# A change to a kernel

A Trainium2 kernel in Tile for eight cores. Each change is traced through the code before it is run; then its result is given, and at the end why.

## The inputs

From the reference program:

~~~python
kernel_name = 'mk_seq_preln_d1_jaxref_r4_2655cb'
~~~

The reference program's inputs, by name, type and shape, before any split over the cores:

~~~text
L0_attn_x: bfloat16 [8, 1024, 256]
L0_attn_W_dt: bfloat16 [256, 256]
L0_attn_b_dt: bfloat16 [256]
L0_attn_W_B: bfloat16 [8, 256]
L0_attn_W_C: bfloat16 [8, 256]
L0_attn_A_log: bfloat16 [256, 8]
L0_attn_D_param: bfloat16 [256]
L0_ffn_gate_w: bfloat16 [15, 256]
L0_ffn_fc1_w: bfloat16 [15, 512, 256]
L0_ffn_fc1_b: bfloat16 [15, 512]
L0_ffn_geglu_mult: bfloat16 [15, 256]
L0_ffn_fc2_w: bfloat16 [15, 256, 256]
L0_ffn_fc2_b: bfloat16 [15, 256]
L0_ffn_s_fc1_w: bfloat16 [1024, 256]
L0_ffn_s_fc1_b: bfloat16 [1024]
L0_ffn_s_geglu_mult: bfloat16 [512]
L0_ffn_s_fc2_w: bfloat16 [256, 512]
L0_ffn_s_fc2_b: bfloat16 [256]
~~~

## The kernel

This version passes the check below.

~~~python
import concourse.tile as tile
from concourse import mybir
from concourse import bass
from concourse.masks import make_identity, make_upper_triangular
from contextlib import ExitStack
AF = mybir.ActivationFunctionType
OP = mybir.AluOpType
F32 = mybir.dt.float32
BF = mybir.dt.bfloat16
AX = mybir.AxisListType
L, D, N, E, F, FS = 1024, 256, 8, 15, 256, 512
NT = L // 128
CH = [(0, 256), (256, 256), (512, 256), (768, 128), (896, 128)]
LD = [(0, 256), (256, 256), (512, 256), (768, 256)]
GRP = [0, 0, 1, 1]
CAP = [160, 128]
GTOK = [512, 384]
NCH = len(CH)
def input_shard_spec():
    return {"L0_attn_x": (("core_a", "core_b", "hbm"), None, None)}
def kernel(tc, ins, outs):
    nc = tc.nc
    out = outs[0]
    ins = {k: (v[:, :, :] if len(v.shape) == 3 else v[:, :] if len(v.shape) == 2 else v[:]) for k, v in ins.items()}
    x = ins["L0_attn_x"]
    with ExitStack() as es:
        cp = es.enter_context(tc.sbuf_pool(name="const", bufs=1))
        sm = es.enter_context(tc.sbuf_pool(name="small", bufs=4))
        rt = es.enter_context(tc.sbuf_pool(name="route", bufs=2))
        ps = es.enter_context(tc.psum_pool(name="psmm", bufs=4))
        pa = es.enter_context(tc.psum_pool(name="psacc", bufs=2))
        p2 = es.enter_context(tc.psum_pool(name="pssm", bufs=1))
        dr = es.enter_context(tc.tile_pool(name="dram", bufs=1, space=bass.MemoryType.DRAM))
        pl_ = es.enter_context(tc.psum_pool(name="pstl", bufs=1))
        wk = es.enter_context(tc.sbuf_pool(name="wk", bufs=2))
        nc.scalar.preload_act_table_set("softplus")
        xs = cp.tile([128, NT, D], BF, name="xs")
        for g in range(2):
            js = slice(g * 4, (g + 1) * 4)
            nc.sync.dma_start(out=xs[:, js], in_=x[0, g * 512:(g + 1) * 512].rearrange("(j p) d -> p j d", p=128))
        wbc = cp.tile([32, D], BF, name="wbc")
        wdt = cp.tile([128, 2, D], BF, name="wdt")
        ve = cp.tile([4, 128], BF, name="ve")
        alog = cp.tile([128, 2, N], BF, name="alog")
        nc.scalar.dma_start(out=wdt[:], in_=ins["L0_attn_W_dt"].rearrange("(h p) d -> p h d", p=128))
        nc.scalar.dma_start(out=wbc[0:8, :], in_=ins["L0_attn_W_B"])
        nc.scalar.dma_start(out=wbc[8:16, :], in_=ins["L0_attn_W_C"])
        nc.scalar.dma_start(out=wbc[16:31, :], in_=ins["L0_ffn_gate_w"])
        nc.scalar.dma_start(out=ve[0:2, :], in_=ins["L0_attn_b_dt"].rearrange("(h p) -> h p", p=128))
        nc.scalar.dma_start(out=ve[2:4, :], in_=ins["L0_attn_D_param"].rearrange("(h p) -> h p", p=128))
        nc.scalar.dma_start(out=alog[:], in_=ins["L0_attn_A_log"].rearrange("(h p) n -> p h n", p=128))
        ident = cp.tile([128, 128], BF, name="ident")
        make_identity(nc, ident[:])
        tri = cp.tile([128, 128], BF, name="tri")
        make_upper_triangular(nc, tri[:], val=1.0, diag=False)
        ones = cp.tile([128, 128], BF, name="ones")
        nc.gpsimd.memset(ones[:], 1.0)
        mhalf = cp.tile([128, NT], F32, name="mhalf")
        nc.gpsimd.memset(mhalf[:], -0.5)
        c_, r_ = (0.1 + 0.001) / 2, (0.1 - 0.001) / 2
        kt = 0.5 / (r_ + 1e-8)
        cb = cp.tile([128, 1], F32, name="cb")
        nc.gpsimd.memset(cb[:], -c_ * kt)
        ioE = cp.tile([128, E], F32, name="ioE")
        for e in range(E):
            nc.gpsimd.memset(ioE[:, e:e + 1], float(e))
        zt = cp.tile([128, 512], BF, name="zt")
        nc.gpsimd.memset(zt[:], 0.0)
        pwm = ps.tile([128, 512], F32, name="pwm", tag="mm")
        for i in range(14):
            nc.tensor.matmul(pwm[:], lhsT=zt[:, 0:128], rhs=zt[:], start=True, stop=True)
        mv = cp.tile([128, NT, 2], F32, name="mv")
        rstd = cp.tile([128, NT], F32, name="rstd")
        xln = rt.tile([128, NT, D], BF, name="xln", tag="xn", bufs=1)
        xlnT = cp.tile([128, 2, L], BF, name="xlnT")
        wdtT = cp.tile([128, 2, D], BF, name="wdtT")
        wbcT = cp.tile([128, 2, 32], BF, name="wbcT")
        bcT = cp.tile([16, L], BF, name="bcT")
        bcd = dr.tile([16, L], BF, name="bcd")
        dt = cp.tile([128, 2, L], F32, name="dt")
        vf = cp.tile([128, 4], F32, name="vf")
        pt = ps.tile([128, 4], BF, name="pv", tag="mm")
        nc.tensor.transpose(pt[:], ve[:], ident[0:4, 0:4])
        nc.vector.tensor_copy(vf[:], pt[:])
        pt = ps.tile([128, 2, D], BF, name="pt", tag="mm")
        for h in range(2):
            for g in range(2):
                nc.tensor.transpose(pt[:, h, g * 128:(g + 1) * 128], wdt[:, g, h * 128:(h + 1) * 128], ident[:])
        nc.scalar.copy(wdtT[:], pt[:])
        pt = ps.tile([128, 2, 32], BF, name="pt", tag="mm")
        for h in range(2):
            nc.tensor.transpose(pt[:, h, 0:31], wbc[0:31, h * 128:(h + 1) * 128], ident[0:31, 0:31])
        nc.scalar.copy(wbcT[:, :, 0:31], pt[:, :, 0:31])
        sp = None
        for g in range(2):
            js = slice(g * 4, (g + 1) * 4)
            sl = slice(g * 512, (g + 1) * 512)
            for j in range(g * 4, (g + 1) * 4):
                st = sm.tile([128, 6], F32, name="st")
                nc.vector.bn_stats(st[:], xs[:, j, :])
                nc.vector.bn_aggr(mv[:, j, :], st[:])
            nc.vector.tensor_scalar(out=rstd[:, js], in0=mv[:, js, 1], scalar1=1e-5, scalar2=None, op0=OP.add)
            nc.gpsimd.tensor_tensor(out=rstd[:, js], in0=rstd[:, js], in1=mhalf[:, js], op=OP.pow)
            for j in range(g * 4, (g + 1) * 4):
                nc.vector.tensor_scalar(out=xln[:, j, :], in0=xs[:, j, :], scalar1=mv[:, j, 0:1], scalar2=rstd[:, j:j + 1],
                                        op0=OP.subtract, op1=OP.mult)
            pt = ps.tile([128, 2, 512], BF, name="pt", tag="mm")
            for h in range(2):
                for jj in range(4):
                    nc.tensor.transpose(pt[:, h, jj * 128:(jj + 1) * 128], xln[:, g * 4 + jj, h * 128:(h + 1) * 128], ident[:])
            nc.vector.tensor_copy(xlnT[:, 0, sl], pt[:, 0])
            nc.scalar.copy(xlnT[:, 1, sl], pt[:, 1])
            pb = pa.tile([16, 512], F32, name="pb", tag="acc")
            for h in range(2):
                nc.tensor.matmul(pb[:], lhsT=wbcT[:, h, 0:16], rhs=xlnT[:, h, sl], start=h == 0, stop=h == 1)
            nc.vector.tensor_copy(bcT[:, sl], pb[:])
            nc.sync.dma_start(out=bcd[:, sl], in_=bcT[:, sl])
            for h in range(2):
                pz = ps.tile([128, 512], F32, name="pz", tag="mm")
                for k in range(2):
                    nc.tensor.matmul(pz[:], lhsT=wdtT[:, k, h * 128:(h + 1) * 128], rhs=xlnT[:, k, sl], start=k == 0, stop=k == 1)
                sp = nc.scalar.activation(out=dt[:, h, sl], in_=pz[:], func=AF.Softplus, bias=vf[:, h:h + 1])
        As = cp.tile([128, 2, N], F32, name="As")
        Ar = cp.tile([128, 2, N], F32, name="Ar")
        dtx = cp.tile([128, 2, L], BF, name="dtx")
        with tc.issue_after(sp.ins):
            nc.scalar.activation(out=As[:], in_=alog[:], func=AF.Tanh, scale=0.5 / (5.0 + 1e-8))
            nc.scalar.activation(out=As[:], in_=As[:], func=AF.Exp, scale=10.0)
            kA = -0.5 / (8.0 + 1e-8)
            nc.vector.tensor_scalar(out=Ar[:], in0=As[:], scalar1=kA, scalar2=None, op0=OP.mult)
            for g in range(2):
                sl = slice(g * 512, (g + 1) * 512)
                nc.scalar.activation(out=dt[:, :, sl], in_=dt[:, :, sl], func=AF.Tanh, scale=kt, bias=cb[:])
                nc.vector.tensor_scalar(out=dt[:, :, sl], in0=dt[:, :, sl], scalar1=r_ / 0.5, scalar2=c_, op0=OP.mult, op1=OP.add)
                nc.vector.tensor_tensor(out=dtx[:, :, sl], in0=dt[:, :, sl], in1=xlnT[:, :, sl], op=OP.mult)
        dgD = cp.tile([128, 2, 128], BF, name="dgD")
        for h in range(2):
            nc.gpsimd.tensor_scalar(out=dgD[:, h, :], in0=ident[:], scalar1=vf[:, 2 + h:3 + h], scalar2=None, op0=OP.mult)
        def load_bc(c):
            t0, TC = LD[c]
            sl = slice(t0, t0 + TC)
            BB = wk.tile([128, N, TC], BF, name="BB")
            CC = wk.tile([128, N, TC], BF, name="CC")
            nc.sync.dma_start(out=BB[:], in_=bcd[0:8, sl].partition_broadcast(128))
            i = nc.sync.dma_start(out=CC[:], in_=bcd[8:16, sl].partition_broadcast(128))
            return BB, CC, i
        bc = [load_bc(0), load_bc(1)]
        vl = cp.tile([102, 128], BF, name="vl")
        b2 = cp.tile([16, D], BF, name="b2")
        s1T = cp.tile([128, 2, 2 * FS], BF, name="s1T")
        s2T = cp.tile([128, 4, D], BF, name="s2T")
        w1T = cp.tile([128, E, 2, 2 * F], BF, name="w1T")
        w2T = cp.tile([128, E, 2, D], BF, name="w2T")
        xsds, ysds = [], []
        for g in range(2):
            xsds.append(dr.tile([E * CAP[g] + GTOK[g], D], BF, name=f"xsd{g}"))
            ysds.append(dr.tile([E * CAP[g] + GTOK[g], D], BF, name=f"ysd{g}"))
        def zero(g):
            rows = E * CAP[g] // 120 // 2
            return nc.sync.dma_start(out=xsds[g][0:E * CAP[g], :].rearrange("(p j r) d -> p j (r d)", p=120, r=2),
                                     in_=zt[0:120].unsqueeze(1).to_broadcast([120, rows, 512]))
        with tc.issue_after(bc[1][2].ins):
            nc.sync.dma_start(out=vl[0:60, :], in_=ins["L0_ffn_fc1_b"].rearrange("e (q p) -> (e q) p", p=128))
            nc.sync.dma_start(out=vl[60:90, :], in_=ins["L0_ffn_geglu_mult"].rearrange("e (q p) -> (e q) p", p=128))
            nc.sync.dma_start(out=vl[90:98, :], in_=ins["L0_ffn_s_fc1_b"].rearrange("(q p) -> q p", p=128))
            nc.sync.dma_start(out=vl[98:102, :], in_=ins["L0_ffn_s_geglu_mult"].rearrange("(q p) -> q p", p=128))
            nc.sync.dma_start(out=b2[0:15, :], in_=ins["L0_ffn_fc2_b"])
            nc.sync.dma_start(out=b2[15:16, :], in_=ins["L0_ffn_s_fc2_b"].rearrange("(a d) -> a d", a=1))
            zl = zero(0)
            nc.sync.dma_start_transpose(out=s1T[:], in_=ins["L0_ffn_s_fc1_w"])
            nc.sync.dma_start_transpose(out=s2T[:], in_=ins["L0_ffn_s_fc2_w"])
        def weights(e0, e1):
            for e in range(e0, e1):
                nc.sync.dma_start_transpose(out=w1T[:, e], in_=ins["L0_ffn_fc1_w"][e])
                i = nc.sync.dma_start_transpose(out=w2T[:, e], in_=ins["L0_ffn_fc2_w"][e])
            return i
        with tc.issue_after(zl.ins):
            wi = weights(0, 5)
        vlf = cp.tile([128, 102], F32, name="vlf")
        ptv = ps.tile([128, 102], BF, name="ptv", tag="mm")
        nc.tensor.transpose(ptv[:], vl[:], ident[0:102, 0:102])
        nc.vector.tensor_copy(vlf[:], ptv[:])
        x2 = cp.tile([128, NT, D], F32, name="x2")
        xn = rt.tile([128, NT, D], BF, name="xn", bufs=1)
        x2nT = cp.tile([128, 2, L], BF, name="x2nT")
        hprev = [None, None]
        mv2 = cp.tile([128, NT, 2], F32, name="mv2")
        rs2 = cp.tile([128, NT], F32, name="rs2")
        das, dbs, hhs, hcs, pys = {}, {}, {}, {}, {}
        def da(c, h):
            t0, TC = LD[c]
            sl = slice(t0, t0 + TC)
            d = wk.tile([128, N * TC], F32, name="da", bufs=4)
            v = d[:].rearrange("p (s n t) -> p s n t", s=2, n=N) if c == 3 else d[:].rearrange("p (s n t) -> p s n t", s=1, n=N)
            for n in range(N):
                nc.scalar.activation(out=v[:, :, n, :], in_=dt[:, h, sl].rearrange("p (s t) -> p s t", s=v.shape[1]), func=AF.Tanh, scale=Ar[:, h, n:n + 1])
            nc.scalar.activation(out=d[:], in_=d[:], func=AF.Exp, scale=8.0 / 0.5)
            das[c, h] = v
            if c == 3:
                das[4, h] = v[:, 1:2]
        def dbx(c, h):
            t0, TC = LD[c]
            sl = slice(t0, t0 + TC)
            d = wk.tile([128, N * TC], BF, name="db")
            if c == 3:
                v = d[:].rearrange("p (s n t) -> p s n t", s=2, n=N)
                for i in range(2):
                    nc.vector.tensor_tensor(out=v[:, i], in0=bc[c][0][:, :, i * 128:(i + 1) * 128],
                                            in1=dtx[:, h, t0 + i * 128:t0 + (i + 1) * 128].unsqueeze(1).to_broadcast([128, N, 128]), op=OP.mult)
                dbs[4, h] = v[:, 1:2]
            else:
                v = d[:].rearrange("p (s n t) -> p s n t", s=1, n=N)
                nc.vector.tensor_tensor(out=v[:, 0], in0=bc[c][0][:], in1=dtx[:, h, sl].unsqueeze(1).to_broadcast([128, N, TC]), op=OP.mult)
            dbs[c, h] = v
        def scan(c, h):
            TC = CH[c][1]
            a, b = das[c, h][:, 0], dbs[c, h][:, 0]
            if c > 0:
                t8 = sm.tile([128, N], F32, name="t8")
                nc.vector.tensor_tensor(out=t8[:], in0=a[:, :, 0], in1=hprev[h][:], op=OP.mult)
                nc.vector.tensor_tensor(out=b[:, :, 0], in0=b[:, :, 0], in1=t8[:], op=OP.add)
            nc.vector.memset(a[:, :, 0:1], 0.0)
            hh = wk.tile([128, N, TC], BF, name="hh", bufs=2)
            nc.vector.tensor_tensor_scan(out=hh[:].rearrange("p n t -> p (n t)"), data0=a.rearrange("p n t -> p (n t)"),
                                         data1=b.rearrange("p n t -> p (n t)"), initial=0.0, op0=OP.mult, op1=OP.add)
            if c < NCH - 1:
                hl = sm.tile([128, N], BF, name=f"hl{h}")
                nc.vector.tensor_copy(hl[:], hh[:, :, TC - 1])
                hprev[h] = hl
            hhs[c, h] = hh
        def hcm(c, h, eng):
            TC = CH[c][1]
            CC = bc[min(c, 3)][1]
            o = 128 if c == 4 else 0
            hc = wk.tile([128, N, TC], BF, name=f"hc{h}", bufs=1)
            eng.tensor_tensor(out=hc[:], in0=hhs[c, h][:], in1=CC[:, :, o:o + TC], op=OP.mult)
            hcs[c, h] = hc
        def ymm(c):
            t0, TC = CH[c]
            J, j0 = TC // 128, t0 // 128
            py = p2.tile([128, J, D], F32, name="py", tag="sm")
            for jj in range(J):
                j = j0 + jj
                for h in range(2):
                    o = py[:, jj, h * 128:(h + 1) * 128]
                    nc.tensor.matmul(o, lhsT=xlnT[:, h, j * 128:(j + 1) * 128], rhs=dgD[:, h, :], start=True, stop=False)
                    nc.tensor.matmul(o, lhsT=ident[:], rhs=xs[:, j, h * 128:(h + 1) * 128], start=False, stop=False)
                    for n in range(N):
                        nc.tensor.matmul(o, lhsT=hcs[c, h][:, n, jj * 128:(jj + 1) * 128], rhs=ident[:], start=False, stop=n == N - 1)
            nc.scalar.copy(x2[:, j0:j0 + J, :], py[:])
            pys[c] = py
        def bn(c):
            t0, TC = CH[c]
            J, j0 = TC // 128, t0 // 128
            for jj in range(J):
                st = sm.tile([128, 6], F32, name="st")
                nc.vector.bn_stats(st[:], pys[c][:, jj, :])
                nc.vector.bn_aggr(mv2[:, j0 + jj, :], st[:])
            js = slice(j0, j0 + J)
            nc.vector.tensor_scalar(out=rs2[:, js], in0=mv2[:, js, 1], scalar1=1e-5, scalar2=None, op0=OP.add)
            nc.gpsimd.tensor_tensor(out=rs2[:, js], in0=rs2[:, js], in1=mhalf[:, js], op=OP.pow)
        plrs = {}
        def norm(c):
            t0, TC = CH[c]
            J, j0 = TC // 128, t0 // 128
            for jj in range(J):
                j = j0 + jj
                nc.vector.tensor_scalar(out=xn[:, j, :], in0=pys[c][:, jj, :], scalar1=mv2[:, j, 0:1], scalar2=rs2[:, j:j + 1], op0=OP.subtract, op1=OP.mult)
            pt = ps.tile([128, 2, TC], BF, name="pt", tag="mm")
            for jj in range(J):
                for h in range(2):
                    nc.tensor.transpose(pt[:, h, jj * 128:(jj + 1) * 128], xn[:, j0 + jj, h * 128:(h + 1) * 128], ident[:])
            nc.scalar.copy(x2nT[:, :, t0:t0 + TC], pt[:])
            plr = p2.tile([128, 2, J, 16], F32, name="plr", tag="sm")
            plrs[c] = plr
            for jj in range(J):
                j = j0 + jj
                for h in range(2):
                    nc.tensor.matmul(plr[:, 0, jj, 0:E], lhsT=x2nT[:, h, j * 128:(j + 1) * 128], rhs=wbcT[:, h, 16:31], start=h == 0, stop=h == 1)
        mkb = cp.tile([128, NT, E], BF, name="mkb")
        RT = {}
        def route1(c):
            t0, TC = CH[c]
            J, j0 = TC // 128, t0 // 128
            dense = c == NCH - 1
            plr = plrs[c]
            lg = rt.tile([128, J, E], F32, name="lg")
            nc.vector.tensor_copy(lg[:], plr[:, 0, :, 0:E])
            m8 = rt.tile([128, J, 8], F32, name="m8")
            ix = rt.tile([128, J, 8], mybir.dt.uint32, name="ix")
            for jj in range(J):
                nc.vector.max(m8[:, jj, :], lg[:, jj, :])
                nc.vector.max_index(ix[:, jj, :], m8[:, jj, :], lg[:, jj, :])
            ixf = rt.tile([128, J, 3], F32, name="ixf")
            nc.vector.tensor_copy(ixf[:], ix[:, :, 0:3])
            M = rt.tile([128, J, 3, E], F32, name="M")
            sh4 = [128, J, 3, E]
            nc.vector.tensor_tensor(out=M[:], in0=ioE[:].unsqueeze(1).unsqueeze(1).to_broadcast(sh4),
                                    in1=ixf[:].unsqueeze(3).to_broadcast(sh4), op=OP.is_equal)
            mk = rt.tile([128, J, E], F32, name="mk")
            nc.vector.tensor_reduce(out=mk[:], in_=M[:].rearrange("p j k e -> p j e k"), axis=AX.X, op=OP.add)
            RT[c] = dict(lg=lg, m8=m8, M=M, mk=mk)
            if not dense:
                first = CH[GRP.index(GRP[c])][0] // 128
                nc.vector.tensor_copy(mkb[:, j0:j0 + J, :], mk[:])
                for jj in range(J):
                    j = j0 + jj
                    for i in range(first, j):
                        nc.tensor.matmul(plr[:, 1, jj, 0:E], lhsT=ones[:], rhs=mkb[:, i, :], start=i == first, stop=False)
                    nc.tensor.matmul(plr[:, 1, jj, 0:E], lhsT=tri[:], rhs=mkb[:, j, :], start=j == first, stop=True)
        def route2(c):
            t0, TC = CH[c]
            J, j0 = TC // 128, t0 // 128
            g = GRP[c]
            sh4 = [128, J, 3, E]
            sh3 = [128, J, E]
            rk = rt.tile([128, J, E], F32, name="rk")
            nc.vector.scalar_tensor_tensor(out=rk[:], in0=ioE[:].unsqueeze(1).to_broadcast(sh3), scalar=float(CAP[g]), in1=plrs[c][:, 1, :, 0:E], op0=OP.mult, op1=OP.add)
            t4 = rt.tile([128, J, 3, E], F32, name="t4")
            nc.vector.tensor_tensor(out=t4[:], in0=RT[c]["M"][:], in1=rk[:].unsqueeze(2).to_broadcast(sh4), op=OP.mult)
            posf = rt.tile([128, J, 3], F32, name="posf")
            nc.vector.tensor_reduce(out=posf[:], in_=t4[:], axis=AX.X, op=OP.add)
            posu = rt.tile([128, J * 3], mybir.dt.uint32, name="posu", bufs=4)
            nc.vector.tensor_copy(posu[:], posf[:].rearrange("p j k -> p (j k)"))
            RT[c]["posu"] = posu
        def scatter(c):
            t0, TC = CH[c]
            J, j0 = TC // 128, t0 // 128
            g = GRP[c]
            for jj in range(J):
                for k in range(3):
                    i = jj * 3 + k
                    sc = nc.gpsimd.indirect_dma_start(out=xsds[g][:, :], out_offset=bass.IndirectOffsetOnAxis(ap=RT[c]["posu"][:, i:i + 1], axis=0),
                                                      in_=xn[:, j0 + jj, :], in_offset=None).ins
                    tc.declare_no_dep(sc, group=f"sc{g}", reason="the scatters write distinct rows")
                    tc.add_to_no_dep_group(f"sc{g}", sc)
        def route3(c):
            t0, TC = CH[c]
            J, j0 = TC // 128, t0 // 128
            dense = c == NCH - 1
            lg, m8, M, mk = (RT[c][k] for k in ("lg", "m8", "M", "mk"))
            sh4 = [128, J, 3, E]
            sh3 = [128, J, E]
            df = rt.tile([128, J, E], F32, name="df")
            nc.vector.tensor_tensor(out=df[:], in0=lg[:], in1=m8[:, :, 0:1].to_broadcast(sh3), op=OP.subtract)
            ex = rt.tile([128, J, E], F32, name="ex")
            th = rt.tile([128, J, E], F32, name="th")
            nc.scalar.activation(out=th[:], in_=df[:], func=AF.Tanh, scale=0.5)
            dn = rt.tile([128, J, E], F32, name="dn")
            nc.vector.tensor_scalar(out=dn[:], in0=th[:], scalar1=-1.0, scalar2=1.0, op0=OP.mult, op1=OP.add)
            nc.vector.reciprocal(dn[:], dn[:])
            nc.vector.scalar_tensor_tensor(out=ex[:], in0=th[:], scalar=1.0, in1=dn[:], op0=OP.add, op1=OP.mult)
            z = rt.tile([128, J], F32, name="z")
            nc.vector.tensor_reduce(out=z[:], in_=ex[:], axis=AX.X, op=OP.add)
            nc.vector.tensor_tensor(out=ex[:], in0=ex[:], in1=mk[:], op=OP.mult)
            s3 = rt.tile([128, J], F32, name="s3")
            nc.vector.tensor_reduce(out=s3[:], in_=ex[:], axis=AX.X, op=OP.add)
            nc.vector.scalar_tensor_tensor(out=s3[:], in0=z[:], scalar=1e-20, in1=s3[:], op0=OP.mult, op1=OP.add)
            nc.vector.reciprocal(s3[:], s3[:])
            comb = rt.tile([128, J, 16], BF, name="comb")
            nc.vector.memset(comb[:, :, 15:16], 1.0)
            nc.vector.tensor_tensor(out=ex[:], in0=ex[:], in1=s3[:].unsqueeze(2).to_broadcast(sh3), op=OP.mult)
            nc.vector.tensor_copy(comb[:, :, 0:E], ex[:])
            w = ex
            if not dense:
                t5 = rt.tile([128, J, 3, E], F32, name="t5", tag="t4")
                nc.vector.tensor_tensor(out=t5[:], in0=M[:], in1=ex[:].unsqueeze(2).to_broadcast(sh4), op=OP.mult)
                w = rt.tile([128, J, 3], F32, name="w", bufs=4)
                nc.vector.tensor_reduce(out=w[:], in_=t5[:], axis=AX.X, op=OP.add)
            ptc = ps.tile([16, TC], BF, name="ptc", tag="mm")
            for jj in range(J):
                nc.tensor.transpose(ptc[:, jj * 128:(jj + 1) * 128], comb[:, jj, :], ident[:])
            cbT = rt.tile([16, TC], BF, name="cbT", bufs=5)
            nc.vector.tensor_copy(cbT[:], ptc[:])
            RT[c].update(w=w, cbT=cbT)
        def fold(e, eng):
            for q in range(2):
                m = vlf[:, 60 + 2 * e + q:61 + 2 * e + q]
                if eng is nc.scalar:
                    nc.scalar.activation(out=w2T[:, e, q, :], in_=w2T[:, e, q, :], func=AF.Copy, scale=m)
                else:
                    eng.tensor_scalar(out=w2T[:, e, q, :], in0=w2T[:, e, q, :], scalar1=m, scalar2=None, op0=OP.mult)
        def fold_s():
            for q in range(4):
                nc.vector.tensor_scalar(out=s2T[:, q, :], in0=s2T[:, q, :], scalar1=vlf[:, 98 + q:99 + q], scalar2=None, op0=OP.mult)
        def gate(a, ge, px, b, dve, xb):
            if dve:
                nc.vector.scalar_tensor_tensor(out=a, in0=px, scalar=b, in1=ge, op0=OP.add, op1=OP.mult)
            else:
                nc.scalar.activation(out=xb, in_=px, func=AF.Identity, bias=b)
        sha = {}
        def shared1(c, dve):
            t0, TC = CH[c]
            sl = slice(t0, t0 + TC)
            a = wk.tile([128, 4, TC], BF, name="as")
            sha[c] = a
            for q2 in range(2):
                pg = ps.tile([128, 2, TC], F32, name="pg", tag="mm")
                px = ps.tile([128, 2, TC], F32, name="px", tag="mm")
                for i in range(2):
                    q = q2 * 2 + i
                    for k in range(2):
                        nc.tensor.matmul(pg[:, i, :], lhsT=s1T[:, k, FS + q * 128:FS + (q + 1) * 128], rhs=x2nT[:, k, sl], start=k == 0, stop=k == 1)
                for i in range(2):
                    q = q2 * 2 + i
                    for k in range(2):
                        nc.tensor.matmul(px[:, i, :], lhsT=s1T[:, k, q * 128:(q + 1) * 128], rhs=x2nT[:, k, sl], start=k == 0, stop=k == 1)
                ge = wk.tile([128, 2, TC], BF, name="ge")
                xb = wk.tile([128, 2, TC], BF, name="xb") if not dve else ge
                for i in range(2):
                    q = q2 * 2 + i
                    nc.scalar.activation(out=ge[:, i, :], in_=pg[:, i, :], func=AF.Gelu, bias=vlf[:, 94 + q:95 + q])
                    gate(a[:, q, :], ge[:, i, :], px[:, i, :], vlf[:, 90 + q:91 + q], dve, xb[:, i, :])
                if not dve:
                    nc.gpsimd.tensor_tensor(out=a[:, q2 * 2:q2 * 2 + 2, :], in0=ge[:], in1=xb[:], op=OP.mult)
        def shared2(c, R):
            t0, TC = CH[c]
            J, j0 = TC // 128, t0 // 128
            a = sha[c]
            pc = pa.tile([128, J, D], F32, name="pc", tag="acc")
            for jj in range(J):
                nc.tensor.matmul(pc[:, jj, :], lhsT=R["cbT"][:, jj * 128:(jj + 1) * 128], rhs=b2[:], start=True, stop=False)
                for q in range(4):
                    nc.tensor.matmul(pc[:, jj, :], lhsT=a[:, q, jj * 128:(jj + 1) * 128], rhs=s2T[:, q, :], start=False, stop=q == 3)
            js = slice(j0, j0 + J)
            nc.vector.tensor_tensor(out=x2[:, js, :], in0=pc[:], in1=x2[:, js, :], op=OP.add)
        NE = [3, 5]
        def xload(g):
            ne = NE[g]
            for e0 in range(0, E, ne):
                xT = wk.tile([128, 2, ne * CAP[g]], BF, name=f"xT{g}", tag="xT", bufs=2)
                nc.sync.dma_start_transpose(out=xT[:], in_=xsds[g][e0 * CAP[g]:(e0 + ne) * CAP[g], :])
                yield xT
        def experts(g, xts):
            C = CAP[g]
            ne = NE[g]
            tail = C - 128
            st = {}
            def second(e):
                a, ysb, pt2 = st.pop(e)
                i3 = e % ne
                e0 = e - i3
                py = pa.tile([128, D], F32, name="pyy", tag="acc")
                for q in range(2):
                    nc.tensor.matmul(py[:], lhsT=a[:, q, 0:128], rhs=w2T[:, e, q, :], start=q == 0, stop=q == 1)
                nc.scalar.copy(ysb[:, i3, :], py[:])
                if tail:
                    for q in range(2):
                        nc.tensor.matmul(pt2[i3 * 32:(i3 + 1) * 32, :], lhsT=a[:, q, 128:C], rhs=w2T[:, e, q, :], start=q == 0, stop=q == 1,
                                         tile_position=(0, i3 * 32))
                if i3 == ne - 1:
                    nc.sync.dma_start(out=ysds[g][e0 * C:(e0 + ne) * C, :].rearrange("(e c) d -> c e d", c=C)[0:128], in_=ysb[:])
                    if tail:
                        yst = wk.tile([96, D], BF, name="yst")
                        nc.vector.tensor_copy(yst[:], pt2[0:96, :])
                        for i in range(ne):
                            nc.sync.dma_start(out=ysds[g][(e0 + i) * C + 128:(e0 + i + 1) * C, :], in_=yst[i * 32:(i + 1) * 32, :])
            for e0 in range(0, E, ne):
                xT = next(xts)
                ysb = wk.tile([128, ne, D], BF, name="ysb")
                pt2 = pl_.tile([128, D], F32, name="pt2", tag="tl") if tail else None
                for e in range(e0, e0 + ne):
                    o = (e - e0) * C
                    pg = ps.tile([128, 2, C], F32, name="pg", tag="mm")
                    px = ps.tile([128, 2, C], F32, name="px", tag="mm")
                    for q in range(2):
                        for k in range(2):
                            nc.tensor.matmul(pg[:, q, :], lhsT=w1T[:, e, k, F + q * 128:F + (q + 1) * 128], rhs=xT[:, k, o:o + C], start=k == 0, stop=k == 1)
                    for q in range(2):
                        for k in range(2):
                            nc.tensor.matmul(px[:, q, :], lhsT=w1T[:, e, k, q * 128:(q + 1) * 128], rhs=xT[:, k, o:o + C], start=k == 0, stop=k == 1)
                    ge = wk.tile([128, 2, C], BF, name="gee")
                    xb = wk.tile([128, 2, C], BF, name="xbe") if g == 0 else ge
                    a = wk.tile([128, 2, C], BF, name="ae", bufs=2)
                    for q in range(2):
                        nc.scalar.activation(out=ge[:, q, :], in_=pg[:, q, :], func=AF.Gelu, bias=vlf[:, 4 * e + 2 + q:4 * e + 3 + q])
                    for q in range(2):
                        gate(a[:, q, :], ge[:, q, :], px[:, q, :], vlf[:, 4 * e + q:4 * e + q + 1], g == 1, xb[:, q, :])
                    if g == 0:
                        nc.gpsimd.tensor_tensor(out=a[:], in0=ge[:], in1=xb[:], op=OP.mult)
                    st[e] = (a, ysb, pt2)
                    if e >= 1:
                        second(e - 1)
                    yield
            second(E - 1)
        def dense_last(R):
            t0, TC = CH[NCH - 1]
            j = t0 // 128
            st = {}
            fin = wk.tile([128, 1, D], BF, name="find")
            def second(e):
                a = st.pop(e)
                py = pa.tile([128, D], F32, name="pyd", tag="acc")
                for q in range(2):
                    nc.tensor.matmul(py[:], lhsT=a[:, q, :], rhs=w2T[:, e, q, :], start=q == 0, stop=q == 1)
                o = fin[:, 0, :] if e == E - 1 else x2[:, j, :]
                nc.vector.scalar_tensor_tensor(out=o, in0=py[:], scalar=R["w"][:, 0, e:e + 1], in1=x2[:, j, :], op0=OP.mult, op1=OP.add)
            for e in range(E):
                pe = ps.tile([128, 4, 128], F32, name="pe", tag="mm")
                for q in (2, 3, 0, 1):
                    for k in range(2):
                        nc.tensor.matmul(pe[:, q, :], lhsT=w1T[:, e, k, q * 128:(q + 1) * 128], rhs=x2nT[:, k, t0:t0 + 128], start=k == 0, stop=k == 1)
                ge = wk.tile([128, 2, 128], BF, name="ged", bufs=2)
                a = wk.tile([128, 2, 128], BF, name="ad", bufs=2)
                for q in range(2):
                    nc.scalar.activation(out=ge[:, q, :], in_=pe[:, 2 + q, :], func=AF.Gelu, bias=vlf[:, 4 * e + 2 + q:4 * e + 3 + q])
                    nc.vector.scalar_tensor_tensor(out=a[:, q, :], in0=pe[:, q, :], scalar=vlf[:, 4 * e + q:4 * e + q + 1], in1=ge[:, q, :], op0=OP.add, op1=OP.mult)
                st[e] = a
                if e >= 1:
                    second(e - 1)
                yield
            second(E - 1)
            yield fin
        def combine(c, R):
            g = GRP[c]
            t0, TC = CH[c]
            J, j0 = TC // 128, t0 // 128
            fin = wk.tile([128, J, D], BF, name="fin", bufs=4)
            for jj in range(J):
                j = j0 + jj
                for k in range(3):
                    gt = wk.tile([128, D], BF, name="gt", bufs=4)
                    ii = jj * 3 + k
                    nc.gpsimd.indirect_dma_start(out=gt[:], out_offset=None, in_=ysds[g][:, :],
                                                 in_offset=bass.IndirectOffsetOnAxis(ap=R["posu"][:, ii:ii + 1], axis=0))
                    o = fin[:, jj, :] if k == 2 else x2[:, j, :]
                    nc.vector.scalar_tensor_tensor(out=o, in0=gt[:], scalar=R["w"][:, jj, k:k + 1], in1=x2[:, j, :], op0=OP.mult, op1=OP.add)
            return fin
        def send(c, fin):
            t0, TC = CH[c]
            J = TC // 128
            every = wk.tile([128, 8, J, D], BF, name="every", tag="da", bufs=4)
            with tc.collective(replica_groups=[list(range(8))], shared_outs=[every[:]], sems=1) as cc:
                (recv,) = cc.sems
                inc = cc.remote_dma_broadcast_einops(every[:], fin[:], remote_sem=recv, repeat="R p j f -> S p R j f")
                cc.wait_inc(recv, inc, acquire=[every[:]])
            for i in range(2):
                if J == 2:
                    sel, rr, tt = every[:, :, i, :], slice(0, 8), t0 + i * 128
                else:
                    sel, rr, tt = every[:, i * 4:(i + 1) * 4, 0, :], slice(i * 4, (i + 1) * 4), t0
                (nc.sync, nc.scalar)[i].dma_start(out=out[rr, tt:tt + 128, :].rearrange("r p d -> p r d"), in_=sel)
        V, P, A = nc.vector, nc.gpsimd, nc.scalar
        ET = mybir.EngineType
        with tc.manual_schedule(engines={ET.DVE, ET.Activation, ET.Pool, ET.PE}):
            da(0, 0); dbx(0, 0); dbx(0, 1); da(0, 1)
            with tc.issue_after(wi.ins):
                bc.append(load_bc(2))
            with tc.issue_after(bc[2][2].ins):
                wi = weights(5, 11)
            scan(0, 0); hcm(0, 0, P); da(1, 0)
            scan(0, 1); hcm(0, 1, P); dbx(1, 0); da(1, 1)
            scan(1, 0); dbx(1, 1); da(2, 0)
            ymm(0); bn(0); hcm(1, 0, P)
            scan(1, 1); da(2, 1)
            norm(0); fold_s()
            with tc.issue_after(wi.ins):
                bc.append(load_bc(3))
            with tc.issue_after(bc[3][2].ins):
                wi = weights(11, E)
            with tc.issue_after(wi.ins):
                zero(1)
            hcm(1, 1, V); route1(0); dbx(2, 0); route2(0); ymm(1); bn(1); scatter(0); dbx(2, 1)
            norm(1); route3(0); route1(1); da(3, 0); route2(1); scatter(1)
            scan(2, 0); hcm(2, 0, P); da(3, 1); fold(0, A); fold(1, A); fold(2, A); route3(1)
            xts = xload(0)
            EA = experts(0, xts)
            shared1(0, False)
            scan(2, 1); hcm(2, 1, V); dbx(3, 0); dbx(3, 1); fold(3, A); fold(4, A); fold(5, A)
            shared1(1, False)
            next(EA); ymm(2); next(EA); fold(6, A)
            scan(3, 0); hcm(3, 0, V); bn(2); next(EA); fold(7, A); next(EA)
            norm(2); scan(3, 1); hcm(3, 1, V); next(EA); fold(8, A); fold(9, A)
            route1(2); route2(2); ymm(3); scatter(2)
            next(EA); fold(10, A); next(EA)
            scan(4, 0); bn(3); hcm(4, 0, V); norm(3); next(EA); fold(11, A); next(EA)
            scan(4, 1); hcm(4, 1, V); next(EA); fold(12, A); next(EA)
            route1(3); route2(3); ymm(4); scatter(3); fold(13, A); fold(14, A)
            bn(4); route3(2); norm(4); next(EA); route3(3); route1(4); route3(4)
            for _ in EA:
                pass
            shared2(0, RT[0]); shared2(1, RT[1])
            xts = xload(1)
            shared1(2, True); shared1(3, True)
            EB = experts(1, xts)
            next(EB); next(EB)
            shared2(2, RT[2]); shared2(3, RT[3])
            for _ in EB:
                pass
            shared1(4, True)
            fins = [combine(c, RT[c]) for c in range(2)]
            DL = dense_last(RT[4])
            next(DL)
            shared2(4, RT[4])
            for find in DL:
                pass
            fins += [combine(c, RT[c]) for c in range(2, 4)]
        for c in range(4):
            send(c, fins[c])
        send(4, find)
~~~

## The check

Each version is built for the chip and then run in the instruction-level simulator with its race detector on. The run must end, and the outputs must be finite and agree with the reference within bounds. A version can fail by a data race, a semaphore race, a deadlock, NaN or inf, wrong values, a read of memory that it has not written, or a refusal by the build. The simulator fills memory that was never written with NaN and refuses most reads of bytes that still belong to an earlier tile. Tile gives a tile its slot at its first write; tiles of one tag take their slots in the order in which the code first writes them, while other ready work may be reordered; a deadlock over slots is found when the kernel is built.

## Change 1, to the kernel above

~~~diff
--- before.py
+++ after.py
@@ -28,8 +28,8 @@
         sm = es.enter_context(tc.sbuf_pool(name="small", bufs=4))
         rt = es.enter_context(tc.sbuf_pool(name="route", bufs=2))
         ps = es.enter_context(tc.psum_pool(name="psmm", bufs=4))
-        pa = es.enter_context(tc.psum_pool(name="psacc", bufs=2))
-        p2 = es.enter_context(tc.psum_pool(name="pssm", bufs=1))
+        pa = es.enter_context(tc.psum_pool(name="psacc", bufs=1))
+        p2 = es.enter_context(tc.psum_pool(name="pssm", bufs=2))
         dr = es.enter_context(tc.tile_pool(name="dram", bufs=1, space=bass.MemoryType.DRAM))
         pl_ = es.enter_context(tc.psum_pool(name="pstl", bufs=1))
         wk = es.enter_context(tc.sbuf_pool(name="wk", bufs=2))
@@ -235,20 +235,21 @@
             hc = wk.tile([128, N, TC], BF, name=f"hc{h}", bufs=1)
             eng.tensor_tensor(out=hc[:], in0=hhs[c, h][:], in1=CC[:, :, o:o + TC], op=OP.mult)
             hcs[c, h] = hc
-        def ymm(c):
-            t0, TC = CH[c]
-            J, j0 = TC // 128, t0 // 128
-            py = p2.tile([128, J, D], F32, name="py", tag="sm")
+        def ymm(c, h):
+            t0, TC = CH[c]
+            J, j0 = TC // 128, t0 // 128
+            if h == 0:
+                pys[c] = p2.tile([128, J, D], F32, name="py", tag="sm")
             for jj in range(J):
                 j = j0 + jj
-                for h in range(2):
-                    o = py[:, jj, h * 128:(h + 1) * 128]
-                    nc.tensor.matmul(o, lhsT=xlnT[:, h, j * 128:(j + 1) * 128], rhs=dgD[:, h, :], start=True, stop=False)
-                    nc.tensor.matmul(o, lhsT=ident[:], rhs=xs[:, j, h * 128:(h + 1) * 128], start=False, stop=False)
-                    for n in range(N):
-                        nc.tensor.matmul(o, lhsT=hcs[c, h][:, n, jj * 128:(jj + 1) * 128], rhs=ident[:], start=False, stop=n == N - 1)
-            nc.scalar.copy(x2[:, j0:j0 + J, :], py[:])
-            pys[c] = py
+                o = pys[c][:, jj, h * 128:(h + 1) * 128]
+                nc.tensor.matmul(o, lhsT=xlnT[:, h, j * 128:(j + 1) * 128], rhs=dgD[:, h, :], start=True, stop=False)
+                nc.tensor.matmul(o, lhsT=ident[:], rhs=xs[:, j, h * 128:(h + 1) * 128], start=False, stop=False)
+                for n in range(N):
+                    nc.tensor.matmul(o, lhsT=hcs[c, h][:, n, jj * 128:(jj + 1) * 128], rhs=ident[:], start=False, stop=n == N - 1)
+        def x2copy(c):
+            t0, TC = CH[c]
+            nc.scalar.copy(x2[:, t0 // 128:(t0 + TC) // 128, :], pys[c][:])
         def bn(c):
             t0, TC = CH[c]
             J, j0 = TC // 128, t0 // 128
@@ -270,8 +271,8 @@
             for jj in range(J):
                 for h in range(2):
                     nc.tensor.transpose(pt[:, h, jj * 128:(jj + 1) * 128], xn[:, j0 + jj, h * 128:(h + 1) * 128], ident[:])
-            nc.scalar.copy(x2nT[:, :, t0:t0 + TC], pt[:])
-            plr = p2.tile([128, 2, J, 16], F32, name="plr", tag="sm")
+            (nc.scalar.copy if c in (2, 3) else nc.vector.tensor_copy)(x2nT[:, :, t0:t0 + TC], pt[:])
+            plr = pl_.tile([128, 2, J, 16], F32, name="plr", tag="tl")
             plrs[c] = plr
             for jj in range(J):
                 j = j0 + jj
@@ -284,20 +285,20 @@
             J, j0 = TC // 128, t0 // 128
             dense = c == NCH - 1
             plr = plrs[c]
-            lg = rt.tile([128, J, E], F32, name="lg")
+            lg = rt.tile([128, J, E], F32, name="lg", bufs=5)
             nc.vector.tensor_copy(lg[:], plr[:, 0, :, 0:E])
-            m8 = rt.tile([128, J, 8], F32, name="m8")
+            m8 = rt.tile([128, J, 8], F32, name="m8", bufs=5)
             ix = rt.tile([128, J, 8], mybir.dt.uint32, name="ix")
             for jj in range(J):
                 nc.vector.max(m8[:, jj, :], lg[:, jj, :])
                 nc.vector.max_index(ix[:, jj, :], m8[:, jj, :], lg[:, jj, :])
             ixf = rt.tile([128, J, 3], F32, name="ixf")
             nc.vector.tensor_copy(ixf[:], ix[:, :, 0:3])
-            M = rt.tile([128, J, 3, E], F32, name="M")
+            M = rt.tile([128, J, 3, E], BF, name="M", bufs=5)
             sh4 = [128, J, 3, E]
             nc.vector.tensor_tensor(out=M[:], in0=ioE[:].unsqueeze(1).unsqueeze(1).to_broadcast(sh4),
                                     in1=ixf[:].unsqueeze(3).to_broadcast(sh4), op=OP.is_equal)
-            mk = rt.tile([128, J, E], F32, name="mk")
+            mk = rt.tile([128, J, E], F32, name="mk", bufs=5)
             nc.vector.tensor_reduce(out=mk[:], in_=M[:].rearrange("p j k e -> p j e k"), axis=AX.X, op=OP.add)
             RT[c] = dict(lg=lg, m8=m8, M=M, mk=mk)
             if not dense:
@@ -452,7 +453,7 @@
                     nc.sync.dma_start(out=ysds[g][e0 * C:(e0 + ne) * C, :].rearrange("(e c) d -> c e d", c=C)[0:128], in_=ysb[:])
                     if tail:
                         yst = wk.tile([96, D], BF, name="yst")
-                        nc.vector.tensor_copy(yst[:], pt2[0:96, :])
+                        nc.scalar.copy(yst[:], pt2[0:96, :])
                         for i in range(ne):
                             nc.sync.dma_start(out=ysds[g][(e0 + i) * C + 128:(e0 + i + 1) * C, :], in_=yst[i * 32:(i + 1) * 32, :])
             for e0 in range(0, E, ne):
@@ -487,7 +488,7 @@
             t0, TC = CH[NCH - 1]
             j = t0 // 128
             st = {}
-            fin = wk.tile([128, 1, D], BF, name="find")
+            fin = wk.tile([128, 1, D], BF, name="find", bufs=1)
             def second(e):
                 a = st.pop(e)
                 py = pa.tile([128, D], F32, name="pyd", tag="acc")
@@ -543,58 +544,66 @@
         V, P, A = nc.vector, nc.gpsimd, nc.scalar
         ET = mybir.EngineType
         with tc.manual_schedule(engines={ET.DVE, ET.Activation, ET.Pool, ET.PE}):
+            def adv(gen, n=1):
+                for _ in range(n):
+                    next(gen, None)
             da(0, 0); dbx(0, 0); dbx(0, 1); da(0, 1)
             with tc.issue_after(wi.ins):
                 bc.append(load_bc(2))
             with tc.issue_after(bc[2][2].ins):
                 wi = weights(5, 11)
-            scan(0, 0); hcm(0, 0, P); da(1, 0)
-            scan(0, 1); hcm(0, 1, P); dbx(1, 0); da(1, 1)
+            scan(0, 0); hcm(0, 0, P); ymm(0, 0); da(1, 0)
+            scan(0, 1); hcm(0, 1, P); ymm(0, 1); dbx(1, 0); da(1, 1)
             scan(1, 0); dbx(1, 1); da(2, 0)
-            ymm(0); bn(0); hcm(1, 0, P)
-            scan(1, 1); da(2, 1)
-            norm(0); fold_s()
+            bn(0); hcm(1, 0, P); ymm(1, 0)
+            scan(1, 1); hcm(1, 1, V); ymm(1, 1); da(2, 1)
+            norm(0); fold_s(); x2copy(0); da(3, 0)
             with tc.issue_after(wi.ins):
                 bc.append(load_bc(3))
             with tc.issue_after(bc[3][2].ins):
                 wi = weights(11, E)
             with tc.issue_after(wi.ins):
                 zero(1)
-            hcm(1, 1, V); route1(0); dbx(2, 0); route2(0); ymm(1); bn(1); scatter(0); dbx(2, 1)
-            norm(1); route3(0); route1(1); da(3, 0); route2(1); scatter(1)
-            scan(2, 0); hcm(2, 0, P); da(3, 1); fold(0, A); fold(1, A); fold(2, A); route3(1)
+            fold(0, P); fold(1, P)
+            bn(1); route1(0); dbx(2, 0); norm(1); x2copy(1); route2(0); scatter(0); da(3, 1)
+            dbx(2, 1); route1(1); fold(5, V); fold(6, V); route2(1); scatter(1)
+            scan(2, 0); hcm(2, 0, P); ymm(2, 0); fold(2, P); fold(3, P); fold(4, P); fold(7, V)
             xts = xload(0)
             EA = experts(0, xts)
             shared1(0, False)
-            scan(2, 1); hcm(2, 1, V); dbx(3, 0); dbx(3, 1); fold(3, A); fold(4, A); fold(5, A)
+            scan(2, 1); hcm(2, 1, V); ymm(2, 1); dbx(3, 0); dbx(3, 1); fold(8, V); fold(9, V); fold(10, V)
             shared1(1, False)
-            next(EA); ymm(2); next(EA); fold(6, A)
-            scan(3, 0); hcm(3, 0, V); bn(2); next(EA); fold(7, A); next(EA)
-            norm(2); scan(3, 1); hcm(3, 1, V); next(EA); fold(8, A); fold(9, A)
-            route1(2); route2(2); ymm(3); scatter(2)
-            next(EA); fold(10, A); next(EA)
-            scan(4, 0); bn(3); hcm(4, 0, V); norm(3); next(EA); fold(11, A); next(EA)
-            scan(4, 1); hcm(4, 1, V); next(EA); fold(12, A); next(EA)
-            route1(3); route2(3); ymm(4); scatter(3); fold(13, A); fold(14, A)
-            bn(4); route3(2); norm(4); next(EA); route3(3); route1(4); route3(4)
-            for _ in EA:
-                pass
-            shared2(0, RT[0]); shared2(1, RT[1])
+            bn(2); adv(EA, 2)
+            scan(3, 0); hcm(3, 0, V); adv(EA); norm(2); x2copy(2); adv(EA); ymm(3, 0)
+            scan(3, 1); hcm(3, 1, V); adv(EA, 1); ymm(3, 1); fold(11, A); fold(12, A)
+            route1(2); bn(3); route2(2); adv(EA); scatter(2); adv(EA); norm(3); x2copy(3); fold(13, A); fold(14, A)
+            scan(4, 0); hcm(4, 0, V); adv(EA); ymm(4, 0); route1(3)
+            scan(4, 1); adv(EA); hcm(4, 1, V); route2(3); scatter(3); ymm(4, 1)
+            adv(EA); bn(4); adv(EA); norm(4); x2copy(4); route1(4); adv(EA); route3(4); adv(EA, 20)
             xts = xload(1)
             shared1(2, True); shared1(3, True)
+            for c in range(2):
+                route3(c); shared2(c, RT[c])
             EB = experts(1, xts)
-            next(EB); next(EB)
-            shared2(2, RT[2]); shared2(3, RT[3])
-            for _ in EB:
-                pass
+            adv(EB, 2)
+            route3(2); shared2(2, RT[2])
+            adv(EB)
+            route3(3); shared2(3, RT[3])
+            adv(EB, 3)
+            fins = [combine(0, RT[0])]
+            adv(EB, 3)
+            fins.append(combine(1, RT[1]))
+            adv(EB, 3)
+            send(0, fins[0]); send(1, fins[1])
+            adv(EB, 20)
             shared1(4, True)
-            fins = [combine(c, RT[c]) for c in range(2)]
             DL = dense_last(RT[4])
-            next(DL)
+            adv(DL)
             shared2(4, RT[4])
-            for find in DL:
-                pass
-            fins += [combine(c, RT[c]) for c in range(2, 4)]
-        for c in range(4):
-            send(c, fins[c])
+            adv(DL, 8)
+            f2 = combine(2, RT[2]); f3 = combine(3, RT[3])
+            adv(DL, 6)
+            find = next(DL)
+        send(2, f2)
+        send(3, f3)
         send(4, find)
~~~

### Trace

**Step 1, the hunks in order.**
- `psacc` goes from 2 bufs to 1, and `pssm` from 1 to 2.
- `ymm` splits into `ymm(c, h)`. The evacuation to `x2` becomes `x2copy(c)`. `py` stays on tag `sm`.
- In `norm`, the engine of the `x2nT` copy depends on c. `plr` moves from `p2` tag `sm` to `pl_` tag `tl`, the tag of `pt2`.
- In `route1`, `lg`, `m8`, `M` and `mk` get bufs=5, and `M` becomes BF.
- The `yst` copy moves to ScalarE. `find` gets bufs=1.
- The schedule is rewritten: `adv`, earlier `da(3, *)`, folds on Pool and VectorE, `route3` later, and two sends inside the manual schedule.

**Step 2, PSUM space.** Tag `mm` takes 4 banks, `acc` 1, `sm` 2 and `tl` 1, which makes 8. The Trainium skill's PSUM page gives 8 banks per partition. `py` with J=2 is 2×256×4 = 2048 bytes, one bank. `plr` is 2×2×16×4 = 256 bytes, padded to one bank. It fits.

**Step 3, accumulation in the split `ymm`.** Does `start=True` for h=1 harm the h=0 columns? The h=0 groups for every jj end with `stop=n == N - 1` before `ymm(c, 1)` is issued on PE. A later `start` clears bits but not data (the Trainium skill, PSUM page), and the closed groups receive nothing more. The sums stand.

**Step 4, slots of `sm`.** `py(0)` and `py(1)` take the two slots. `ymm(2, 0)` needs `py(0)` released; its readers are `bn(0)`, `norm(0)` and `x2copy(0)`, all written earlier. `ymm(3, 0)` follows `x2copy(1)`, and `ymm(4, 0)` follows `x2copy(2)`. No cycle here.

**Step 5, `hc`, `da` and `db`.**
- `hcm(1, 0, P)` reuses the single `hc0` after `ymm(0, 0)`.
- `da(3, 0)` is the seventh `da` tile of 4 slots, so it needs `da(1, 0)` released. Its last reader is `scan(1, 0)`, written earlier. `da(3, 1)` needs `scan(1, 1)`, also earlier.
- `dbx(2, 0)` needs `scan(1, 0)`, and `dbx(2, 1)` needs `scan(1, 1)`. Both are earlier.

**Step 6, `tl` for c=0 and c=1.** The order is `route1(0); dbx(2, 0); norm(1); x2copy(1); route2(0)`. In `norm(1)`, the write of `plr(1)` on PE waits for `plr(0)`, whose last reader is the `rk` instruction of `route2(0)` on VectorE. Does VectorE reach it? Before it stand the `xn` instructions of `norm(1)`, which do not need `plr(1)`, and its `x2nT` copy, which needs only the PE transposes, and those precede the `plr` matmuls. So VectorE arrives, `rk` runs and the slot comes free. The PE matmuls of `route1(0)` were issued before `norm(1)`. `plr(1)` is released by `route2(1)`, before any expert. This crossing is harmless.

**Step 7, when `pt2` is open.** For g=0, `tail = C - 128` is 160 − 128 = 32, so `pt2 = pl_.tile([128, D], F32, name="pt2", tag="tl")` exists for each group of 3 experts. It takes the slot at its first write, in `second(e0)`. It is last read by `nc.scalar.copy(yst[:], pt2[0:96, :])` in `second(e0 + 2)`. The line `if e >= 1: second(e - 1)` makes `second` lag by one advance:
- advance 1: e=0, no `second`
- advance 2: e=1, `second(0)`, `pt2` of group 0 takes the slot
- advance 3: e=2, `second(1)`
- advance 4: e=3, `second(2)`, then `yst` and release
- advance 5: e=4, `second(3)`, group 1 takes the slot

**Step 8, `norm(2)` against that window.** Before `norm(2)` stand `bn(2); adv(EA, 2)` and then `scan(3, 0); hcm(3, 0, V); adv(EA)`. That is three advances, and no earlier line advances `EA`. Group 0's `pt2` is therefore open when `norm(2)` writes `plr(2)` through `nc.tensor.matmul(plr[:, 0, jj, 0:E], ...)`.

That write needs the only `tl` slot. The slot is released after the ScalarE copy to `yst`, which needs the matmuls `pt2[i3 * 32:(i3 + 1) * 32, :]` of `second(2)`. Those are issued in the fourth advance, after `x2copy(2)`, so they come later on PE.

Can PE take them first? `tc.manual_schedule(engines={ET.DVE, ET.Activation, ET.Pool, ET.PE})` names PE, so its instructions keep the written order. PE waits at the `plr(2)` matmul for a release that depends on a later PE instruction. The cycle closes.

**Step 9, the reverse crossing.** Suppose `plr(2)` did have the slot. Advance 4 is between `norm(2)` and `ymm(3, 0)`, and advance 5 precedes `route1(2)`. Advance 5's `second(3)` writes the `pt2` of group 1 while `plr(2)` still awaits the `route1(2)` matmuls and the `rk` read of `route2(2)`. `route1(2)` has PE matmuls into `plr[:, 1, ...]` after `second(3)` in PE order, so this too is a cycle. The sharing fails in both directions and does not hang on one miscount.

**Step 10, remaining places.**
- `acc` with one buffer: `pyy`, `pc` and `pyd` are each filled and evacuated before the next one is needed, which costs overlap only.
- `route3(4)` now precedes `route3(0)`. Its `ex` stays live as `R["w"]` until `dense_last` ends, with 2 slots. One slot remains for the `ex` of the others if slots come from a free pool; strict rotation would block it.
- `M` in BF holds 0 and 1 exactly, and `mk` and `posf` are reduced into F32.
- `DL`: 1 + 8 + 6 = 15 advances, and then `find = next(DL)` receives `fin`.
- The `yst` copy on ScalarE reads PSUM and writes SBUF, which is legal.

**Step 11, weighing.** The cycle of step 8 is met on every schedule that keeps PE in written order. It is a cycle over slots, so the build should report it before any value is computed. Nothing found earlier refuses the build for space or operands. The forecast is a deadlock over the `tl` slot shared by `plr` and `pt2`. The residual doubt is whether the scheduler could slip `second(2)` ahead of `norm(2)`.

Verdict before the run: it deadlocks (chance of passing: 6 in 100).

### Result

The version deadlocked.

~~~text
concourse.bass_interp.DeadlockException: Deadlock detected!
Tile xT0_1324 (needed by I-1325, InstDmaTransposeAnt from kernel.py::433) is waiting for a slot of tag 'xT' of pool 'wk' (bufs=2); all of that tag's slots are held by xT0_1159, xT0_993.
Tile plr_987 (needed by I-988, InstMatmult from kernel.py::280) is waiting for a slot of tag 'tl' of pool 'pstl' (bufs=1); all of that tag's slots are held by pt2_902.
If the tiles on a line above must be live at the same time, raise bufs= for their tag or give some of them another tag.
Core 0, ins I-989, InstMatmult from kernel.py::280 deadlocked waiting for instruction I-988, InstMatmult from kernel.py::280 to start in instruction I-989
Core 0, ins I-990, InstMatmult from kernel.py::280 deadlocked waiting for instruction I-989, InstMatmult from kernel.py::280 to start in instruction I-990
Core 0, ins I-999, InstMatmult from kernel.py::469 deadlocked waiting for instruction I-991, InstMatmult from kernel.py::280 to start in instruction I-999
Core 0, ins I-1000, InstMatmult from kernel.py::469 deadlocked waiting for instruction I-999, InstMatmult from kernel.py::469 to start in instruction I-1000
Core 0, ins I-1001, InstMatmult from kernel.py::469 deadlocked waiting for instruction I-1000, InstMatmult from kernel.py::469 to start in instruction I-1001
Core 0, ins I-1003, InstMatmult from kernel.py::472 deadlocked waiting for instruction I-1002, InstMatmult from concourse/kerne
~~~

## Trying a fix

Step 8 found it: `plr_987`, needed by I-988, waits for the one `tl` slot, held by `pt2_902`. Returning `plr` to `sm` separates them. A similar slip: tag `as` has two slots, yet `shared1(2, True)` precedes `route3(0)` and `shared2(0)`, so the loop must move up.

~~~diff
--- before.py
+++ after.py
@@ -273,5 +273,5 @@
                     nc.tensor.transpose(pt[:, h, jj * 128:(jj + 1) * 128], xn[:, j0 + jj, h * 128:(h + 1) * 128], ident[:])
             (nc.scalar.copy if c in (2, 3) else nc.vector.tensor_copy)(x2nT[:, :, t0:t0 + TC], pt[:])
-            plr = pl_.tile([128, 2, J, 16], F32, name="plr", tag="tl")
+            plr = p2.tile([128, 2, J, 16], F32, name="plr", tag="sm")
             plrs[c] = plr
             for jj in range(J):
@@ -581,8 +581,8 @@
             scan(4, 1); adv(EA); hcm(4, 1, V); route2(3); scatter(3); ymm(4, 1)
             adv(EA); bn(4); adv(EA); norm(4); x2copy(4); route1(4); adv(EA); route3(4); adv(EA, 20)
+            for c in range(2):
+                route3(c); shared2(c, RT[c])
             xts = xload(1)
             shared1(2, True); shared1(3, True)
-            for c in range(2):
-                route3(c); shared2(c, RT[c])
             EB = experts(1, xts)
             adv(EB, 2)
~~~

With two `sm` slots, each `py` or `plr` finds one freed by an `x2copy` or a `route2` that does not need the waiting PE write; `x2copy` runs on ScalarE. `tl` then serves only successive `pt2`. The moved loop frees both `as` tiles first. PSUM stays at 8 banks and no SBUF is added. The `ex` of `route3(4)` holds one slot of two, which a free pool allows; the two sends inside the manual schedule remain the main doubt. Chance of passing: 85 in 100.

The patched version passed the check.

The run confirms that the two hunks together pass the check; the patched version was not run on a chip. The patch cures both slot cycles, though neither hunk was tested alone. It gives up the move of `plr` to `tl`, and the placing of `shared1(2, True)` and `shared1(3, True)` ahead of `shared2(0)`. Another cure for the second cycle would be bufs=4 on `as`; neither it nor its SBUF room was tested.

## Why change 1 failed

The deciding rule comes from the code: `tc.manual_schedule` names PE and VectorE, so each keeps its written order, and no first write may stand, on one engine, ahead of an instruction that its slot's release needs. A release that comes later in the text on another engine is harmless if nothing that it needs waits for the write or stands behind it on its engine: in the patched version `plr(0)` is written before `x2copy(0)`, which ScalarE runs without it. The `xT` line of the message follows from the `tl` cycle: the PE matmuls that read `xT0_993` and `xT0_1159` stand behind I-988. In the first kernel `plr` was in `p2` under `sm`, apart from `pt2`, so the lag of `second` could not reach it.

The second cycle, which the message does not name and which is read from the code, falls under the same rule. The `as` tiles of chunks 0 and 1 are held until `shared2(0)` and `shared2(1)`. A third `as` write on VectorE stood ahead of `route3(0)`, whose `cbT` `shared2(0)` needs. The first kernel ran both `shared2` calls before `shared1(2, True)`.

On a chip. The build stops while the instructions are being ordered, so no program exists and nothing reaches a chip.

The trace in hindsight. The forecast was right. Step 8 decided it, setting its count of three advances against step 7's list; both recount correctly.

The gap is an omission: neither step 1 nor step 10 notes that `shared1(2, True)` had moved ahead of `shared2(0, RT[0])`, so the two-slot `as` cycle was missed. The patched version does not have it.

The result settles step 11's doubt: PE did not slip `second(2)` ahead. Step 10's doubt about `ex` is settled by the patched version, which still runs `route3(4)` before `route3(0)`, so strict rotation does not block it. Step 9's reverse crossing was not run; the patched version lacks it, because `plr` no longer shares `tl`. Step 8's reliance on written order was read from the name `manual_schedule`, and the message bears it out.

To carry over. When a tile moves to a tag with few slots, or calls are reordered under a manual schedule, list for each tag the first write and last read of every tile in engine order. Check that no first write stands, on its own engine, ahead of an instruction that leads to the release it needs, and that no other engine on the way to that release waits for the write.
